# Expert-slot phase: one slot fewer, row-number copies on GpSimd, and store-paced row loads in the attention phase

A Trainium2 kernel in raw Bass, reviewed for correctness before it was run.

## The reference

~~~python
import numpy as np
import jax
import jax.numpy as jnp
def _softmax(x, axis=-1):
    return jax.nn.softmax(x, axis=axis)
def _gelu(x):
    return jax.nn.gelu(x, approximate=True)
def _silu(x):
    return jax.nn.silu(x)
def _sigmoid(x):
    return jax.nn.sigmoid(x)
def _layernorm(x, axis=-1, eps=1e-05):
    m = jnp.mean(x, axis=axis, keepdims=True)
    v = jnp.var(x, axis=axis, keepdims=True)
    return (x - m) / jnp.sqrt(v + eps)
def _scatter_add(tgt, idx, src, axis=0):
    return tgt.at[idx].add(src)
def _segment_sum(src, seg, n):
    return jax.ops.segment_sum(src, seg, n)
kernel_name = 'mk_xattn_ffn_d1_seqx_r8_f3c8b1'
def setup_inputs(seed: int=0):
    np.random.seed(seed)
    _w = jnp.asarray
    def _rec_inputs():
        import jax
        import jax.numpy as jnp
        _rk = jax.random.key(seed)
        x = -0.0002928 + 1 * jax.random.normal(jax.random.fold_in(_rk, 1), (64, 64, 256), jnp.float32)
        _lenS = 64 - jax.random.randint(jax.random.fold_in(_rk, 7), (64,), 0, max(1, 64 // 4) + 1, jnp.int32)
        _lenS2 = 64 - jax.random.randint(jax.random.fold_in(_rk, 8), (64,), 0, max(1, 64 // 4) + 1, jnp.int32)
        _ctx_2048P = jax.random.normal(jax.random.fold_in(_rk, 11), (64, 16, 256), jnp.float32)
        _ctx_2048c = jax.random.dirichlet(jax.random.fold_in(_rk, 511), 0.3 * jnp.ones((16,), jnp.float32), (64, 64))
        _ctx_2048t = jnp.einsum('bsk,bkd->bsd', _ctx_2048c, _ctx_2048P)
        _ctx_2048t = _ctx_2048t * jax.lax.rsqrt(jnp.mean(jnp.square(_ctx_2048t)) + 1e-12) * 0.953939
        ctx_2048 = -1.39393e-06 + 0.999914 * (_ctx_2048t + 0.3 * jax.random.normal(jax.random.fold_in(_rk, 611), (64, 64, 256), jnp.float32))
        return (x, ctx_2048)
    x, ctx_2048 = _rec_inputs()
    def _L0_xattn_setup():
        import math
        import jax, jax.numpy as jnp
        import numpy as np
        N_HEADS = 8
        CHANNELS = 64
        K_CH = CHANNELS // N_HEADS
        THETA = 10000.0
        def _rope_freqs(length, dim):
            inv_freq = 1.0 / THETA ** (jnp.arange(0, dim, 2, dtype=jnp.float32) / dim)
            f = jnp.arange(length, dtype=jnp.float32)[:, None] * inv_freq[None, :]
            return jnp.concatenate([f, f], axis=-1)
        def _apply_rotary(pos, t):
            half = t.shape[-1] // 2
            rot = jnp.concatenate([-t[..., half:], t[..., :half]], axis=-1)
            return t * jnp.cos(pos) + rot * jnp.sin(pos)
        def _proj(inp, W, b):
            return jnp.einsum('oc,bct->bot', W, inp) + b[None, :, None]
        key = jax.random.key(seed)
        ks = jax.random.split(key, 10)
        B, C, T = (4, CHANNELS, 256)
        bound = math.sqrt(6.0 / (C + C))
        def w(k):
            return jax.random.uniform(k, (C, C), jnp.float32, -bound, bound)
        return {'x': jax.random.normal(ks[0], (B, C, T), jnp.float32), 'c': jax.random.normal(ks[1], (B, C, T), jnp.float32), 'Wq': w(ks[2]), 'bq': jnp.zeros((C,), jnp.float32), 'Wk': w(ks[3]), 'bk': jnp.zeros((C,), jnp.float32), 'Wv': w(ks[4]), 'bv': jnp.zeros((C,), jnp.float32), 'Wo': w(ks[5]), 'bo': jnp.zeros((C,), jnp.float32)}
    _L0_xattn_all = _L0_xattn_setup()
    _L0_xattn_in = {k: v for k, v in _L0_xattn_all.items() if k in ('Wq', 'bq', 'Wk', 'bk', 'Wv', 'bv', 'Wo', 'bo')}
    del _L0_xattn_all
    def _L0_ffn_setup():
        import jax, jax.numpy as jnp
        import numpy as np
        TOPK = 2
        NORM_TOPK = True
        SCALE = 1.0
        EPS = 1e-09
        key = jax.random.key(seed)
        ks = jax.random.split(key, 9)
        h, i, E = (256, 128, 16)
        std = 0.02
        return {'x': jax.random.normal(ks[0], (1, 256, h), jnp.float32), 'Wr': jax.random.normal(ks[1], (E, h), jnp.float32) * std, 'bias': jnp.zeros((E,), jnp.float32), 'Wg': jax.random.normal(ks[2], (E, h, i), jnp.float32) * std, 'Wu': jax.random.normal(ks[3], (E, h, i), jnp.float32) * std, 'Wd': jax.random.normal(ks[4], (E, i, h), jnp.float32) * std, 'sWg': jax.random.normal(ks[5], (h, i), jnp.float32) * std, 'sWu': jax.random.normal(ks[6], (h, i), jnp.float32) * std, 'sWd': jax.random.normal(ks[7], (i, h), jnp.float32) * std}
    _L0_ffn_all = _L0_ffn_setup()
    _L0_ffn_in = {k: v for k, v in _L0_ffn_all.items() if k in ('Wr', 'bias', 'Wg', 'Wu', 'Wd', 'sWg', 'sWu', 'sWd')}
    del _L0_ffn_all
    return {'x': x, 'ctx_2048': ctx_2048, 'L0_xattn_Wq': _L0_xattn_in['Wq'], 'L0_xattn_bq': _L0_xattn_in['bq'], 'L0_xattn_Wk': _L0_xattn_in['Wk'], 'L0_xattn_bk': _L0_xattn_in['bk'], 'L0_xattn_Wv': _L0_xattn_in['Wv'], 'L0_xattn_bv': _L0_xattn_in['bv'], 'L0_xattn_Wo': _L0_xattn_in['Wo'], 'L0_xattn_bo': _L0_xattn_in['bo'], 'L0_ffn_Wr': _L0_ffn_in['Wr'], 'L0_ffn_bias': _L0_ffn_in['bias'], 'L0_ffn_Wg': _L0_ffn_in['Wg'], 'L0_ffn_Wu': _L0_ffn_in['Wu'], 'L0_ffn_Wd': _L0_ffn_in['Wd'], 'L0_ffn_sWg': _L0_ffn_in['sWg'], 'L0_ffn_sWu': _L0_ffn_in['sWu'], 'L0_ffn_sWd': _L0_ffn_in['sWd']}
def reference(x, ctx_2048, L0_xattn_Wq, L0_xattn_bq, L0_xattn_Wk, L0_xattn_bk, L0_xattn_Wv, L0_xattn_bv, L0_xattn_Wo, L0_xattn_bo, L0_ffn_Wr, L0_ffn_bias, L0_ffn_Wg, L0_ffn_Wu, L0_ffn_Wd, L0_ffn_sWg, L0_ffn_sWu, L0_ffn_sWd):
    import jax
    import jax.numpy as jnp
    def _L0_xattn_ref(x, c, Wq, bq, Wk, bk, Wv, bv, Wo, bo):
        import math
        import jax, jax.numpy as jnp
        import numpy as np
        N_HEADS = 8
        CHANNELS = 64
        K_CH = CHANNELS // N_HEADS
        THETA = 10000.0
        def _rope_freqs(length, dim):
            inv_freq = 1.0 / THETA ** (jnp.arange(0, dim, 2, dtype=jnp.float32) / dim)
            f = jnp.arange(length, dtype=jnp.float32)[:, None] * inv_freq[None, :]
            return jnp.concatenate([f, f], axis=-1)
        def _apply_rotary(pos, t):
            half = t.shape[-1] // 2
            rot = jnp.concatenate([-t[..., half:], t[..., :half]], axis=-1)
            return t * jnp.cos(pos) + rot * jnp.sin(pos)
        def _proj(inp, W, b):
            return jnp.einsum('oc,bct->bot', W, inp) + b[None, :, None]
        b, _, t_t = x.shape
        t_s = c.shape[2]
        q_emb = _rope_freqs(t_t, K_CH)
        k_emb = _rope_freqs(t_s, K_CH)
        def split_heads(t):
            return t.reshape(b, N_HEADS, K_CH, t.shape[2]).transpose(0, 1, 3, 2)
        q = split_heads(_proj(x, Wq, bq))
        k = split_heads(_proj(c, Wk, bk))
        v = split_heads(_proj(c, Wv, bv))
        q = _apply_rotary(q_emb, q)
        k = _apply_rotary(k_emb, k)
        scores = jnp.einsum('bhtc,bhsc->bhts', q, k) / math.sqrt(K_CH)
        p_attn = jax.nn.softmax(scores, axis=-1)
        out = jnp.einsum('bhts,bhsc->bhtc', p_attn, v)
        out = out.transpose(0, 1, 3, 2).reshape(b, N_HEADS * K_CH, t_t)
        return _proj(out, Wo, bo)
    def _L0_ffn_ref(x, Wr, bias, Wg, Wu, Wd, sWg, sWu, sWd):
        import jax, jax.numpy as jnp
        import numpy as np
        TOPK = 2
        NORM_TOPK = True
        SCALE = 1.0
        EPS = 1e-09
        b, s, h = x.shape
        E = Wr.shape[0]
        xt = x.reshape(b * s, h)
        logits = xt @ Wr.T + bias
        probs = jax.nn.softmax(logits, axis=-1)
        topk_val, topk_idx = jax.lax.top_k(probs, TOPK)
        if NORM_TOPK:
            w = topk_val / (jnp.sum(topk_val, axis=-1, keepdims=True) + EPS)
        else:
            w = topk_val
        w = w * SCALE
        g = jnp.einsum('th,ehi->tei', xt, Wg)
        u = jnp.einsum('th,ehi->tei', xt, Wu)
        y = jnp.einsum('tei,eih->teh', jax.nn.silu(g) * u, Wd)
        oh = jax.nn.one_hot(topk_idx, E, dtype=x.dtype)
        routed = jnp.einsum('tke,tk,teh->th', oh, w, y)
        shared = jax.nn.silu(xt @ sWg) * (xt @ sWu) @ sWd
        return (routed + shared).reshape(b, s, h)
    x = x + _L0_xattn_ref(_layernorm(x, axis=-1), ctx_2048, L0_xattn_Wq, L0_xattn_bq, L0_xattn_Wk, L0_xattn_bk, L0_xattn_Wv, L0_xattn_bv, L0_xattn_Wo, L0_xattn_bo)
    x = x + _L0_ffn_ref(_layernorm(x, axis=-1), L0_ffn_Wr, L0_ffn_bias, L0_ffn_Wg, L0_ffn_Wu, L0_ffn_Wd, L0_ffn_sWg, L0_ffn_sWu, L0_ffn_sWd)
    return x
_drawn_inputs = setup_inputs
def setup_inputs(seed=0):
    import zlib
    import numpy as np
    out = dict(_drawn_inputs(seed))
    spreads = {'L0_xattn_bq': (0.0, 0.1),
     'L0_xattn_bk': (0.0, 0.676),
     'L0_xattn_bv': (0.0, 0.389),
     'L0_xattn_bo': (0.0, 0.333),
     'L0_ffn_bias': (0.0, 0.8)}
    factors = {'L0_ffn_Wr': 7.57,
     'L0_ffn_Wg': 7.009,
     'L0_ffn_Wu': 6.93,
     'L0_ffn_Wd': 6.93,
     'L0_ffn_sWg': 5.048,
     'L0_ffn_sWu': 4.928,
     'L0_ffn_sWd': 4.959}
    for name, (base, spread) in spreads.items():
        noise = np.random.default_rng([zlib.crc32(name.encode()), seed]).standard_normal(out[name].shape)
        drawn = base * np.exp(spread * noise) if base else spread * noise
        out[name] = jnp.asarray(drawn.astype(out[name].dtype))
    for name, factor in factors.items():
        out[name] = (out[name] * factor).astype(out[name].dtype)
    return out
~~~

## The kernel before

This version passed the check below.

Parts that the change does not touch are left out, as marked.

~~~python
import itertools
from contextlib import ExitStack
import concourse.bass as bass
from concourse import mybir
ALU = mybir.AluOpType
ACT = mybir.ActivationFunctionType
AX = mybir.AxisListType
F32 = mybir.dt.float32
BF16 = mybir.dt.bfloat16
I32 = mybir.dt.int32
class Step:
    def __init__(self, r, i=None, turn=4):
        self.r, self.i, self.turn = r, i, turn
    def batch(self, off=0):
        return self.r + off if self.i is None else self.turn * self.i + (self.r + off)
    def pair(self, off=0):
        h = (self.r + off) // 2
        return h if self.i is None else self.turn // 2 * self.i + h
    def mod(self, n, off=0):
        return (self.r + off) % n
    def odd_pair(self, off=0):
        return (self.r + off) // 2 % 2
# ... lines 23 to 25 left out
    def pairs(self, off, per=1, add=0):
        v = per * ((self.r + off) // 2) + add
        return v if self.i is None else (self.turn // 2 * per) * self.i + v
    def turns(self, off, n, per, add=0):
        v = per * ((self.r + off) // n) + add
        return v if self.i is None else (self.turn // n * per) * self.i + v
# ... lines 32 to 40 left out
def xattn_moe(nc, x, ctx_in, w6, bias6, rope, ident_in, w_router, b_router, w_gu, w_down,
              shared_gu, shared_down, counts, below, out):
    NB, C, T = 64, 64, 256
    P = 128
    H, D = 8, 8
    ORDER = (0, 2, 4, 6, 1, 3, 5, 7)
    NP = NB // 2
    PARTS = 3
    KR = PARTS * PARTS * D
    MROW = 96
    SCALE = float(D) ** -0.5
    EPS = 1e-5
    E, I = 16, 128
    TT = NP
    NS = 80
    ROW = T + 4
    BIG = 1024.0
    REGION = 4224
    BLANK = E * REGION
    RING = 12
    GROUP = 4
    SIZES = (4,) * 7 + (2, 2)
    GROUPS = len(SIZES)
    W = GROUP * E
    NC = GROUPS * E
    def first_of(g):
        return sum(SIZES[:g])
    def ranked(g, ops):
        return 1 + sum(16 + n for n in SIZES[:g]) + ops
    def placed(g, k):
        return ranked(g, 12 + SIZES[g] + 2 * k + 2)
    EARLY = 28
    SPOTS = ((64, 3), (64, 5), (64, 7), (65, 3), (65, 6), (66, 3), (68, 1), (68, 4), (68, 6), (69, 1), (69, 4),
# ... lines 74 to 76 left out
    LATE_COPY = 28
    PLACED = [(8 * g + 17, 6) for g in range(6)] + [(61, 6), (66, 1), (69, 2)]
    slots = nc.dram_tensor("slots", (BLANK + P, ROW), F32, kind="Internal").ap()
    results = nc.dram_tensor("results", (2 * TT * P, T), F32, kind="Internal").ap()
    SLOTS = PARTS + 2 * PARTS - 1
    scratch = nc.dram_tensor("parts", (NB, SLOTS, C, T), BF16, kind="Internal").ap()
    with ExitStack() as stack:
        def sb(name, shape, dt=F32):
            return stack.enter_context(nc.sbuf_tensor(name, shape, dt))
        def psum(name):
            return stack.enter_context(nc.psum_tensor(name, [P, 512], F32))
        def sem(name):
            return stack.enter_context(nc.semaphore(name))
        X = sb("X", [P, NP, T])
# ... lines 91 to 109 left out
        QK = sb("QK", [P, 8, H, T], BF16)
        Q = [QK[:, i] for i in range(4)]
        K = [QK[:, 4 + i] for i in range(4)]
        M = sb("M", [P, 2, 2 * H])
# ... lines 114 to 116 left out
        V = [wide[:, 1024 * i:1024 * i + 1024].rearrange("p (s b h e) -> p s b h e", s=2, b=2, h=H) for i in range(2)]
        Pr = [sb(f"Pr{i}", [P, 2 * T]) for i in range(H)]
        Vcols = [wide[:, 1024 * i:1024 * i + 1024] for i in range(2)]
        O = sb("O", [P, T])
        rden = sb("rden", [P, 16])
        On = [sb(f"On{i}", [P, 2, P]) for i in range(2)]
        OT = sb("OT", [P, T])
        st2 = sb("st2", [P, 6])
        mv2 = sb("mv2", [P, 2, 2])
        vv = sb("vv", [P, 2, 4])
        newton = sb("newton", [P, 3])
        ring = sb("ring", [P, RING, ROW])
        xT_all = sb("xT_all", [P, TT, 2, P])
        xTs = [xn[:, i].rearrange("p (c n) -> p c n", c=2) for i in range(2)]
        blank = sb("blank", [P, ROW])[:]
        wr = sb("wr", [P, 2, E])
        wgu = QK[:].bitcast(F32).rearrange("p a h t -> p (a h t)").rearrange("p (e c i) -> p e c i", e=E, c=2)
        wd = sb("wd", [P, E, T])
        late = parts_sb[:].bitcast(F32)
        sgu = late[:, 0:512].rearrange("p (c i) -> p c i", c=2)
        sd = late[:, 512:768]
        cnt = sb("cnt", [P, E + TT + NS + E * E])
        low = sb("low", [P, 2, P])
        br = sb("br", [P, E])
        LG = sb("LG", [P, TT * E])
        route_sb = sb("route_sb", [P, 6, W])
        CU = sb("CU", [P, GROUPS + 1, W])
        GE, PA, PB, OH0, OH1, MM = [route_sb[:, i] for i in range(6)]
        ix = sb("ix", [P, 2, GROUP])[:]
        m1 = sb("m1", [P, 2, TT])[:]
        slot = sb("slot", [P, 2, TT], I32)
        small = sb("small", [P, 3, E])
        base, fill_at, ones = small[:, 0], small[:, 1].bitcast(I32), small[:, 2, 0:1]
        total, n_new, le, use = [sb(name, [P, NC]) for name in ("total", "n_new", "le", "use")]
        n_i = sb("n_i", [P, NC], I32)
        n_f, end, at_row = [sb(name, [P, NC + E]) for name in ("n_f", "end", "at_row")]
        slope, taken_by = sb("slope", [P, 2, NC]), sb("taken_by", [P, 2, NC])
        tab_f = sb("tab_f", [P, 4])
        tile_no = sb("tile_no", [P, 2])
        table = sb("table", [1, 2, P], I32)
        owner, first_row = table[:, 0], table[:, 1]
        prob = On[0][:, 0, :].rearrange("p (k n) -> p k n", n=TT)
        gate = On[1][:, 1, 0:2 * TT].rearrange("p (k n) -> p k n", n=TT)
        Lm, Le = Pr[4], Pr[5]
        own_gu = [Pr[6 + i][:].rearrange("p (c i) -> p c i", c=2) for i in range(2)]
        ids_out = sb("ids_out", [P, 8], mybir.dt.int32)
        xg = wide[:].rearrange("p (a t) -> p a t", a=8)
        sg = work[:, 0:2].rearrange("p a b t -> p a (b t)")
        aT = [work[:, 2 + i].rearrange("p b t -> p (b t)") for i in range(2)]
        ys = [Pr[n // 2][:, T * (n % 2):T * (n % 2) + T] for n in range(8)]
        pair_in = xT_all[:, 0:24].rearrange("p (m k n) c t -> p m k n (c t)", m=3, k=2, n=4)
        bank_s = [psum(f"bank_s{i}") for i in range(3)]
        bank_st = [psum(f"bank_st{i}") for i in range(2)]
        bank_o = psum("bank_o")
# ... lines 171 to 175 left out
        S_BANK = (taken[:H], taken[H:])
        S_BACK = [[next(d for d in range(1, 9) if taken[H * m + k - d] == taken[H * m + k]) for k in range(H)]
# ... lines 178 to 252 left out
        s_ssi = sem("s_ssi")
        s_sa = sem("s_sa")
        s_sd = sem("s_sd")
        s_sx = sem("s_sx")
        s_t = sem("s_t")
        s_te = sem("s_te")
        s_g = sem("s_g")
        s_si = sem("s_si")
        s_a = sem("s_a")
        s_d = sem("s_d")
        s_ye = sem("s_ye")
        s_comb = sem("s_comb")
        s_hs = sem("s_hs")
        s_second = sem("s_second")
        s_xg = [sem(f"s_xg{i}") for i in range(8)]
        s_put = [sem(f"s_put{i}") for i in range(8)]
        s_idc = sem("s_idc")
        s_y = [sem(f"s_y{i}") for i in range(3)]
        s_o = [sem(f"s_o{i}") for i in range(2)]
        FIRST, LAST = -8, 73
        DRAIN = 64
        LOOP = None
        def steps(eng, step, first=FIRST, loop=LOOP, last=LAST, turn=4):
            for b in range(first, loop[0] if loop else last):
                step(Step(b, None, turn))
            if not loop:
                return
            with eng.Fori(loop[0] // turn, loop[1] // turn) as i:
                for r in range(turn):
                    step(Step(r, i, turn))
            for b in range(loop[1], last):
                step(Step(b, None, turn))
        def implied(eng, at, sem_, value):
            if at.r < 16 or at.r >= NS:
                wait(eng, sem_, value)
        PAD = 64
        MINUS = -1.0058441162109375
        Qf, Kf = [q.bitcast(F32) for q in Q], [k.bitcast(F32) for k in K]
        def shared_tile(at, k):
            return SPOTS.index((at.r, k)) if (at.r, k) in SPOTS else -1
        def fill_rows(half, engine):
            _, rows = nc.values_load_multi_w_load_instructions(
                fill_at[0:1, E // 2 * half:E // 2 * (half + 1)], engines=[engine], min_val=0, max_val=BLANK - P,
                skip_runtime_bounds_check_because="a region's first row and a count of at most 4096")
            return rows
        def apart(eng):
            eng.wait_ge(s_w, 48)
        block = stack.enter_context(nc.Block())
        @block.sync
        def _(sp):
            def load_x(g):
                sp.dma_start(X[:, 4 * g:4 * g + 4, :],
                             x.rearrange("(n p) t -> p n t", p=P)[:, 4 * g:4 * g + 4, :]).then_inc(s_x[g], 16)
# ... lines 306 to 323 left out
            def weights(n):
# ... lines 325 to 328 left out
                if n == 1:
                    sp.dma_start(cnt[:], counts).then_inc(s_wr, 16)
                    sp.dma_start(low[:], below).then_inc(s_wr, 16)
                if n == 2:
# ... lines 333 to 346 left out
            def step(at):
# ... lines 348 to 352 left out
                if at.i is None and at.r == 60:
                    late_weights()
                if at.i is None and at.r == DRAIN:
                    expert_weights()
                if at.r % 2 == 0 and at.has(8):
# ... lines 358 to 367 left out
                if at.has(3):
                    batch = known(at.batch(3))
                    c = at.mod(4, 3)
                    q_written, k_written = known(at.turns(3, 4, 32, 32)), known(at.turns(3, 4, 64, 64))
                    used = known(at.value(8, 0))
                    alone(s_ptw[2 * at.odd_pair(3)], q_written)
                    alone(s_ptw[2 * at.odd_pair(3) + 1], k_written)
                    alone(s_ST, used)
                    src = scratch[bass.ds(batch, 1)].rearrange("a s c t -> (a s) (c t)")
                    for dst, slot, turn in ((Q[c], 0, 0), (K[c], PARTS, C * T)):
                        g = src[slot:slot + 1]
                        rows = [[H * T, PARTS * D], [turn, PARTS], [1, H * T]]
                        sp.dma_start(dst[0:KR].rearrange("r h t -> r (h t)"),
                                     bass.AP(tensor=g.tensor, offset=g.offset, ap=rows)).then_inc(s_stk[c], 16)
                if at.has(1):
                    alone(s_tme, at.value(1, 2))
                    c = at.mod(4, 1)
                    m = at.mod(2, 1)
                    sp.dma_start(Q[c][MROW:MROW + 2].rearrange("r h t -> r (h t)"), Mt[:, m, :]).then_inc(s_mr[m], 16)
                if at.has(5):
                    pair = known(at.pair(5))
                    alone(s_pt, at.value(1, 6))
                    n, qk_ = at.mod(4, 5), at.mod(2, 5)
                    dst = scratch.rearrange("(n b) s c t -> n b c s t", b=2)
                    for half in range(2):
                        to = dst[bass.ds(pair, 1), half:half + 1].rearrange("n b c s t -> (n b c) s t")
                        own = parts[C * half:C * half + C, at.odd_pair(5), qk_]
                        sp.dma_start(to[:, PARTS * qk_:PARTS * qk_ + PARTS], own).then_inc(s_ptw[n], 16)
                        if qk_:
                            sp.dma_start(to[:, 2 * PARTS:SLOTS], own[:, 0:PARTS - 1, :]).then_inc(s_ptw[n], 16)
# ... lines 398 to 401 left out
            def feed(at):
                if at.has(0, NS):
                    read = known(at.value(1, -7))
                    row = early[at.r] if at.i is None and at.r < 8 else nc.values_load(first_row[0:1, bass.ds(at.batch(), 1)], engines=[mybir.EngineType.SP],
                                         min_val=0, max_val=BLANK,
                                         skip_runtime_bounds_check_because="at most the blank tile's row by its minimum")
                    alone(s_idc, read)
                    sp.dma_start(xg[:, at.mod(8), :], slots[bass.ds(row, P), :]).then_inc(s_xg[at.mod(8)], 16)
            sp.wait_ge(s_owner, 1)
            _, early = nc.values_load_multi_w_load_instructions(
                first_row[0:1, 0:8], engines=[mybir.EngineType.SP], min_val=0, max_val=BLANK,
                skip_runtime_bounds_check_because="at most the blank tile's row by its minimum")
            sp.wait_ge(s_first, 16 * TT)
            sp.wait_ge(s_second, 16 * TT)
            sp.wait_ge(s_fill, 16 * (E + 1))
            sp.wait_ge(s_PV, 2 * NB)
            res = results[0:2 * TT * P].rearrange("(k g p n) t -> p g k n t", k=2, n=4, p=P)
            sp.wait_ge(s_sd, EARLY)
            put_rows = [0] * 8
            def gather(g):
                for i in range(8):
                    needed = (slots_for(g) - i + 7) // 8
                    if needed > put_rows[i]:
                        sp.wait_ge(s_put[i], 16 * needed)
                        put_rows[i] = needed
                if g >= 3:
                    sp.wait_ge(s_comb, first_of(g - 2))
                a = first_of(g) % 4
                for k in range(2):
                    sp.dma_start(pair_in[:, g % 3, k, 0:SIZES[g]],
                                 res[:, first_of(g) // 4, k, a:a + SIZES[g]]).then_inc(s_y[g % 3], 16)
            def put_out(g):
                first, end = first_of(g), first_of(g + 1)
                sp.wait_ge(s_comb, end)
                sp.dma_start(out.rearrange("(n p) t -> p n t", p=P)[:, first:end], X[:, first:end, :]).then_inc(s_o[g % 2], 16)
            for n in range(NS):
                if n >= 36 and n % 8 == 4:
                    gather(n // 8 - 4)
                if n >= 50 and n % 8 == 2:
                    put_out(n // 8 - 6)
# ... lines 442 to 449 left out
            for i in range(2):
                sp.wait_ge(s_o[i], 16 * ((GROUPS - i + 1) // 2))
        @block.gpsimd
        def _(pool):
            pieces = [(w[:], 0.0)]
            for i in range(2):
                pieces += [(V[i][:, :, :, :, 0:8], 0.0), (V[i][:, :, :, :, 9:32], 0.0), (V[i][:, :, :, :, 8:9], 1.0)]
            for n, (piece, fill) in enumerate(pieces):
                wait(pool, s_zero, n)
                nc.gpsimd.memset(piece, fill).then_inc(s_zero, 1)
            pool.wait_ge(s_zero, len(pieces))
            nc.gpsimd.memset(blank, 0.0).then_inc(s_blank, 1)
            pool.wait_ge(s_blank, 1)
            nc.gpsimd.iota(blank[:, T:T + 1].bitcast(mybir.dt.int32), pattern=[[0, 1]], base=2 * TT * P,
                           channel_multiplier=1).then_inc(s_blank, 1)
            pool.wait_ge(s_blank, 2)
            nc.gpsimd.memset(ring[:, :, T + 1:ROW], 0.0).then_inc(s_id, 1)
            nc.gpsimd.iota(tile_no[:, 0:1].bitcast(I32), pattern=[[0, 1]], base=0,
                           channel_multiplier=1).then_inc(s_const, 1)
            numbered = [1]
            STORES = {}
            for g in range(5):
                for k in range(2):
                    STORES[8 * g + 19 + 4 * k] = [("number", g, k, 0, 0), ("store", g, k, 4 * g, 4 * g + 2)]
                    STORES[8 * g + 21 + 4 * k] = [("store", g, k, 4 * g + 2, 4 * g + 4)]
            STORES[59] = [("number", 5, 0, 0, 0), ("store", 5, 0, 20, 22)]
            STORES[60] = [("store", 5, 0, 22, 24)]
            STORES[62] = [("number", 5, 1, 0, 0), ("store", 5, 1, 20, 22)]
            STORES[63] = [("store", 5, 1, 22, 24), ("number", 6, 0, 0, 0), ("store", 6, 0, 24, 26)]
            STORES[64] = [("store", 6, 0, 26, 28)]
            STORES[65] = [("number", 7, 0, 0, 0), ("number", 7, 1, 0, 0), ("number", 6, 1, 0, 0), ("store", 6, 1, 24, 28)]
            STORES[67] = [("store", 7, 0, 28, 30), ("store", 7, 1, 28, 30)]
            def number(g, k):
                first = GROUP * g % RING
                if GROUP * g < LATE_COPY:
                    wait(pool, (s_second, s_first)[k], 16 * GROUP * (g - 2 if k == 0 else g + 1))
                else:
                    first = (first + GROUP * k) % RING
                    wait(pool, s_second, 16 * GROUP * (g - 2 + k))
                nc.gpsimd.iota(ring[:, first:first + GROUP, T:T + 1].bitcast(I32), pattern=[[1, GROUP], [0, 1]],
                               base=TT * P * k + GROUP * P * g, channel_multiplier=GROUP).then_inc(s_id, 1)
                numbered[0] += 1
                pool.wait_ge(s_id, numbered[0])
            def scatter(g, k, first, end):
                pool.wait_ge(s_rt, placed(g, k))
                if k == 1 and first >= LATE_COPY:
                    pool.wait_ge(s_xc, (end - LATE_COPY) // 2)
                for n in range(first, end):
                    row = (n + GROUP * k if n >= LATE_COPY else n) % RING
                    pool.indirect_dma_start(
                        out=slots, out_offset=bass.IndirectOffsetOnAxis(ap=slot[:, k, n:n + 1], axis=0),
                        in_=ring[:, row, :], in_offset=None).then_inc((s_first, s_second)[k], 16)
            def step(at):
                if at.r % 2 == 0 and at.has(-4):
                    p = at.odd_pair(-4)
                    y, t = vv[:, p, 3:4], newton[:, 0:1]
                    if at.pair(-4) % GROUP == 0:
                        wait(pool, s_second, 16 * (at.pair(-4) - RING + GROUP))
                    wait(pool, s_guess, at.pairs(-4, add=1))
                    nc.gpsimd.tensor_tensor(y, vv[:, p, 0:1], newton[:, 1:2], ALU.pow).then_inc(s_nw, 1)
                    wait(pool, s_nw, at.pairs(-4, 3, 1))
                    nc.gpsimd.tensor_tensor(t, mv2[:, p, 0:1], y, ALU.mult).then_inc(s_nw, 1)
                    wait(pool, s_nw, at.pairs(-4, 3, 2))
                    nc.gpsimd.tensor_tensor(vv[:, p, 0:1], newton[:, 2:3], t, ALU.subtract).then_inc(s_nw, 1)
                for what, g, k, first, end in STORES.get(at.r, ()):
                    if what == "number":
                        number(g, k)
                    else:
                        scatter(g, k, first, end)
                if at.has(6):
                    p, h = at.odd_pair(6), at.mod(2)
                    wait(pool, s_rope, at.value(1, 7))
                    wait(pool, s_pt, at.value(1, 5))
                    nc.gpsimd.tensor_tensor(qk[:, h], rc[:, h], rs[:, h], ALU.add).then_inc(s_qk, 1)
                    wait(pool, s_ptw[at.mod(4, 6)], at.turns(6, 4, 64 if h else 32))
                    nc.gpsimd.tensor_tensor(parts[:, p, h, 0, :], rc[:, h], rs[:, h], ALU.add).then_inc(s_p1, 1)
                    wait(pool, s_p1, at.value(1, 7))
                    nc.gpsimd.tensor_tensor(rest[:, h], qk[:, h], parts[:, p, h, 0, :], ALU.subtract).then_inc(s_r1, 1)
                    nc.gpsimd.tensor_tensor(parts[:, p, h, 1, :], qk[:, h], parts[:, p, h, 0, :],
                                            ALU.subtract).then_inc(s_p2, 1)
                if at.has(2):
                    c = at.mod(2)
                    wait(pool, s_red, at.value(8, 24))
                    wait(pool, s_TM, at.value(1, 1))
                    nc.gpsimd.tensor_tensor(Mb[:, c, 0, :], M[:, c, :], newton[:, 2:3].to_broadcast([P, 2 * H]),
                                            ALU.subtract).then_inc(s_hi, 1)
                    wait(pool, s_hi, at.value(1, 3))
                    nc.gpsimd.tensor_tensor(Mb[:, c, 1, :], M[:, c, :], Mb[:, c, 0, :],
                                            ALU.subtract).then_inc(s_msp, 1)
                if at.has(6):
                    p, h = at.odd_pair(6), at.mod(2)
                    wait(pool, s_p2, at.value(1, 7))
                    nc.gpsimd.tensor_tensor(parts[:, p, h, 2, :], rest[:, h], parts[:, p, h, 1, :],
                                            ALU.subtract).then_inc(s_pt, 1)
            steps(pool, step)
            for k in range(2):
                scatter(8, k, 30, 32)
            def put(at):
                if at.has(-2, NS):
                    wait(pool, s_ye, at.value(1, -1))
                    pool.indirect_dma_start(
                        out=results, out_offset=bass.IndirectOffsetOnAxis(
                            ap=ids_out[:, at.mod(8, -2):at.mod(8, -2) + 1], axis=0),
                        in_=ys[at.mod(8, -2)], in_offset=None,
                        bounds_check=2 * TT * P - 1, oob_is_err=False).then_inc(s_put[at.mod(8, -2)], 16)
            steps(pool, put, 0, None, NS + 2)
        @block.scalar
        def _(act):
            act.wait_ge(s_mv1, 4)
            nc.scalar.activation(std1[:, 0:4], mv1[:, 0:4, 1], ACT.Sqrt, bias=eps[:, 0:1]).then_inc(s_std1, 1)
            fills = []
            def shared_silu(n):
                wait(act, s_sa, n - 1)
                wait(act, s_sg, n + 1)
                nc.scalar.activation(sg[:, n % 2, 0:I], up_bank[n % 2][:, 0:I], ACT.Silu).then_inc(s_ssi, 1)
            def step(at):
# ... lines 566 to 573 left out
                for k in range(H):
# ... lines 575 to 600 left out
                    if k == 2 and at.has(1):
                        m = at.mod(2, 1)
                        wait(act, s_TM, at.value(1, 2))
                        wait(act, s_mr[m], at.turns(1, 2, 16))
                        nc.scalar.activation(Mt[:, m, :], bank_a[:].bitcast(BF16)[0:4 * H, 0:P], ACT.Copy).then_inc(s_tme, 1)
                    if k == 2 and at.has(-1):
# ... lines 607 to 623 left out
                    n = shared_tile(at, k)
                    if 0 <= n < EARLY:
                        shared_silu(n)
                    if (at.r, k) == (69, 7):
# ... lines 628 to 637 left out
            def own_weights(n):
                if n % 8 == 0:
                    experts.extend(nc.values_load_multi_w_load_instructions(
                        owner[0:1, n:n + 8], engines=[mybir.EngineType.Activation], min_val=0, max_val=E - 1,
                        skip_runtime_bounds_check_because="a sum of steps that return to 0, at most E - 1")[1])
                wait(act, s_g, n - 1)
                nc.scalar.activation(own_gu[n % 2], wgu[:, bass.ds(experts[n], 1), :, :].rearrange("p a c i -> p (a c) i"),
# ... lines 645 to 648 left out
            def tile(at, n, base):
                if at.has(0, n):
                    implied(act, at, s_g, at.value(1, base - 1))
                    wait(act, s_t, at.value(1, base + 1))
                    nc.scalar.activation(xTs[at.mod(2)][:], tile_bank[at.mod(2)][:, 0:2 * P]
                                         .rearrange("p (c n) -> p c n", c=2), ACT.Copy).then_inc(s_te, 1)
                if at.has(-1, n):
                    if at.i is None and at.r == 1:
                        act.wait_ge(s_sa, EARLY)
                    implied(act, at, s_a, at.value(1, base - 2))
                    wait(act, s_g, at.value(1, base))
                    nc.scalar.activation(sg[:, at.mod(2, -1), 0:I], up_bank[at.mod(2, -1)][:, 0:I],
                                         ACT.Silu).then_inc(s_si, 1)
                if at.has(1, n):
                    own_weights(at.r + 1)
            steps(act, lambda at: tile(at, NS, 0), 0, None, NS + 1)
            act.wait_ge(s_a, NS)
            for n in range(EARLY, TT):
                shared_silu(n)
        @block.vector
        def _(dve):
# ... lines 670 to 701 left out
            def by_expert(t):
                return t[:].rearrange("p (n e) -> p n e", e=E)
            def over_experts(v, n=TT):
                return v.rearrange("p (n o) -> p n o", o=1).to_broadcast([P, n, E])
            def numbers(size):
                return cnt[:, 0:E].rearrange("p (o e) -> p o e", o=1).to_broadcast([P, size, E])
            def by_group(v):
                return v.rearrange("p (g e) -> p g e", e=E)
            def in_groups(v):
                return v.rearrange("p (o e) -> p o e", o=1).to_broadcast([P, GROUPS, E])
            def constants():
# ... lines 713 to 718 left out
                nc.vector.memset(CU[:, 0, 0:E], 0.0).then_inc(s_const, 1)
                nc.vector.tensor_scalar(base, cnt[:, 0:E], 1024.0, float(REGION), ALU.add, ALU.mult).then_inc(s_const, 1)
                dve.wait_ge(s_const, 3)
                nc.vector.tensor_copy(tile_no[:, 1:2], tile_no[:, 0:1].bitcast(I32))
                nc.vector.tensor_copy(CU[0:1, 0, 0:E], base[0:1]).then_inc(s_rt, 1)
            def route(g, n):
# ... lines 725 to 762 left out
            DUE = {(60, 3): (6, range(0, 2)), (60, 5): (6, range(2, 4)), (60, 6): (6, range(4, 6)),
# ... lines 764 to 769 left out
            SPREAD = {(0, 6): (0,), (0, 7): (1,), (1, 0): (2,), (1, 1): (3,), (1, 6): (4,), (1, 7): (5,),
# ... lines 771 to 779 left out
            def shared_products(n, first, end):
                if first <= n - 1 < end:
                    j = n - 1
                    wait(dve, s_sd, j - 1)
                    wait(dve, s_ssi, j + 1)
                    nc.vector.tensor_tensor(aT[j % 2][:, 0:P], sg[:, j % 2, 0:I], up_bank[j % 2][:, I:2 * I],
                                            ALU.mult).then_inc(s_sa, 1)
                if first <= n - 3 < end:
                    j = n - 3
                    wait(dve, s_sd, j + 1)
                    nc.vector.tensor_tensor(X[:, j, :], X[:, j, :], down_bank[j % 2][:, 0:T],
                                            ALU.add).then_inc(s_sx, 1)
# ... lines 792 to 829 left out
            TABLES = {(69, 5): (0, 1, 2, 3), (69, 7): (4, 5, 6), (70, 1): (7, 8, 9), (70, 3): (10, 11, 12)}
            rest_of_pairs = {-6: (4, 6), -5: (6, 14), -4: (14, 23), -3: (23, NP)}
            def step(at):
                for k in range(H):
# ... lines 834 to 893 left out
                    n = shared_tile(at, k)
                    shared_products(n, 0, EARLY)
                    g, ops = due(at, k)
                    for n in ops:
# ... lines 898 to 910 left out
                    stats(*rest_of_pairs[at.r])
                if at.i is None and at.r == 0:
                    scales(4, NP)
            steps(dve, step)
            def product(at, n, base):
                if at.has(-1, n):
                    if at.i is None and at.r == 1:
                        dve.wait_ge(s_sd, EARLY)
                    implied(dve, at, s_d, at.value(1, base - 2))
                    wait(dve, s_si, at.value(1, base))
                    nc.vector.tensor_tensor(aT[at.mod(2, -1)][:, 0:P], sg[:, at.mod(2, -1), 0:I],
                                            up_bank[at.mod(2, -1)][:, I:2 * I], ALU.mult).then_inc(s_a, 1)
            def slot_products(at):
                product(at, NS, 0)
                if at.has(-1, NS):
                    wait(dve, s_put[at.mod(8, -1)], at.turns(-1, 8, 16))
                    nc.vector.tensor_copy(ids_out[:, at.mod(8, -1):at.mod(8, -1) + 1],
                                          xg[:, at.mod(8, -1), T:T + 1].bitcast(I32)).then_inc(s_idc, 1)
                if at.has(-2, NS):
                    wait(dve, s_d, at.value(1, -1))
                    implied(dve, at, s_put[at.mod(8, -4)], at.turns(-2, 8, 16))
                    nc.vector.tensor_copy(ys[at.mod(8, -2)], down_bank[at.mod(2)][:, 0:T]).then_inc(s_ye, 1)
            def gates(n):
                dve.wait_ge(s_ex, 3)
                if n == 0:
                    then(nc.vector.tensor_reduce(prob[:, 2, :], by_expert(Le), AX.X, ALU.add))
                if n == 1:
                    then(nc.vector.reciprocal(prob[:, 3, :], prob[:, 2, :]))
                if n == 2:
                    then(nc.vector.tensor_tensor(prob[:, 1, :], prob[:, 0, :], prob[:, 3, :], ALU.mult))
                if n == 3:
                    then(nc.vector.scalar_tensor_tensor(prob[:, 2, :], prob[:, 3, :], 1e-9, prob[:, 1, :], ALU.add, ALU.add))
                if n == 4:
                    then(nc.vector.reciprocal(prob[:, 0, :], prob[:, 2, :]))
                if n == 5:
                    nc.vector.tensor_tensor(gate[:, 0, :], prob[:, 3, :], prob[:, 0, :], ALU.mult)
                    then(nc.vector.tensor_tensor(gate[:, 1, :], prob[:, 1, :], prob[:, 0, :], ALU.mult))
            def combine(g, j):
                k, n = j // SIZES[g], j % SIZES[g]
                p = first_of(g) + n
                if j == 0:
                    dve.wait_ge(s_y[g % 3], 32 * (g // 3 + 1))
                    dve.wait_ge(s_sx, first_of(g + 1))
                if k == 1:
                    dve.wait_ge(s_hs, p + 1)
                nc.vector.scalar_tensor_tensor(X[:, p, :], pair_in[:, g % 3, k, n, :], gate[:, k, p:p + 1], X[:, p, :],
                                               ALU.mult, ALU.add).then_inc((s_hs, s_comb)[k], 1)
            def step_of_slots(at):
                slot_products(at)
                if 12 <= at.r < 18:
                    gates(at.r - 12)
                g, j = (at.r - 33) // 8, (at.r - 33) % 8
                if 0 <= g < 6:
                    combine(g, j)
                if at.r >= 81 and g == 6:
                    for j in range(2 * (at.r - 81), 2 * (at.r - 80)):
                        combine(g, j)
            steps(dve, step_of_slots, 0, None, NS + 2)
            dve.wait_ge(s_d, NS)
            for j in range(2, 8):
                combine(6, j)
            for n in range(EARLY + 1, TT + 3):
                shared_products(n, EARLY, TT)
            for g in range(7, GROUPS):
                for j in range(2 * SIZES[g]):
                    combine(g, j)
        @block.tensor
        def _(pe):
            pe.wait_ge(s_wd, 32)
            pe.wait_ge(s_w, 48)
            nc.tensor.matmul(bank_a[:, 0:1], w[:, 5, :], bias[:, 5:6], start=True, stop=True).then_inc(s_bo, 1)
            pe.wait_ge(s_beff, 1)
            def held(at, bank, main):
                for sem_, value, most in ((main,) if at.i is not None else (main, *readers(at, bank))):
# ... lines 985 to 994 left out
            def shared_matmuls(n, first, end):
# ... lines 996 to 1003 left out
                if first <= n - 2 < end:
# ... lines 1005 to 1007 left out
                    nc.tensor.matmul(down_bank[j % 2][:, 0:T], aT[j % 2][:, 0:P], sd[:],
                                     start=True, stop=True).then_inc(s_sd, 1)
            def values(at, group):
                off = -group
# ... lines 1012 to 1024 left out
            def step(at):
                even = at.r % 2 == 0
                for k in range(H):
# ... lines 1028 to 1038 left out
                    if k == 4 and at.has(6):
# ... lines 1040 to 1043 left out
                        else:
                            wait(pe, s_ck[p], at.turns(5, 4, 16, 16))
                            held(at, bank_b, (s_x2, at.pairs(-3, add=1), NP))
                        source = xn if even else ctx_k
# ... lines 1048 to 1100 left out
                    if even and k == 7 and at.has(2):
                        p = at.odd_pair(2)
                        wait(pe, s_cv[p], at.turns(2, 4, 16, 16))
                        held(at, bank_a, (s_On, at.value(1, 0), NB))
                        if at.i is None:
# ... lines 1106 to 1137 left out
                    if n == 0:
                        pe.wait_ge(s_late, 32)
                        pe.wait_ge(s_exp, H * NB)
                        pe.wait_ge(s_red, H * NB)
                    shared_matmuls(n, 0, EARLY)
            pe.wait_ge(s_bo, 2)
            pe.wait_ge(s_zero, 7)
            steps(pe, step)
            pe.wait_ge(s_owner, 1)
            def tile(at, n, base, load, gate_up, down):
                if at.has(0, n):
# ... lines 1149 to 1151 left out
                    for c in range(2):
                        last = nc.tensor.transpose(tile_bank[at.mod(2)][:, P * c:P * c + P],
                                                   rows_[:, P * c:P * c + P], ident[:])
                    last.then_inc(s_t, 1)
                if at.has(-1, n):
                    m = at.mod(2, -1)
                    implied(pe, at, s_te, at.value(1, base))
                    implied(pe, at, s_a, at.value(1, base - 2))
                    if at.i is None and at.r == 1:
                        pe.wait_ge(s_sa, EARLY)
                    weights = gate_up(at)
                    for u in range(2):
# ... lines 1164 to 1167 left out
                if at.has(-2, n):
                    m = at.mod(2, -2)
                    if at.i is None and at.r == 2:
                        pe.wait_ge(s_sx, EARLY)
                        pe.wait_ge(s_wx, 16 * 4)
                    implied(pe, at, s_ye, at.value(1, base - 3))
                    weights = down(at)
                    wait(pe, s_a, at.value(1, base - 1))
# ... lines 1176 to 1178 left out
            def slot_rows(at):
                wait(pe, s_xg[at.mod(8)], at.turns(0, 8, 16, 16))
                return xg[:, at.mod(8), :]
            def slot_gate_up(at):
                wait(pe, s_own, at.value(1, 0))
# ... lines 1184 to 1191 left out
            def expert_of(at, off):
# ... lines 1193 to 1196 left out
                return e
            steps(pe, lambda at: tile(at, NS, 0, slot_rows, slot_gate_up, slot_down), 0, None, NS + 2)
            pe.wait_ge(s_a, NS)
            for n in range(EARLY, TT + 2):
                if n == EARLY + 2:
                    pe.wait_ge(s_ye, NS)
                shared_matmuls(n, EARLY, TT)
def kernel(**inputs):
    import numpy as np
    import concourse.bacc as bacc
    from concourse.bass_utils import run_bass_kernel_spmd as run
    H, D, T = 8, 8, 256
# ... lines 1209 to 1219 left out
    ang = np.arange(T, dtype=np.float32)[None, :] * np.tile(freq, 2)[:, None]
    sign = np.where(np.arange(D) < D // 2, -1.0, 1.0).astype(np.float32)[:, None]
    one = np.stack([np.cos(ang), np.sin(ang) * sign], axis=1).astype(np.float32)
    rope = np.tile(np.repeat(one, H, axis=0), (2, 1, 1))
    arrays = {"x_dram": x, "ctx_dram": ctx, "w6": np.ascontiguousarray(w6),
              "bias6": np.ascontiguousarray(np.tile(b6, (2, 1))), "rope": np.ascontiguousarray(rope),
              "ident_dram": np.eye(128, dtype=np.float32)}
    m = {n: np.asarray(inputs["L0_ffn_" + n]) for n in ("Wr", "bias", "Wg", "Wu", "Wd", "sWg", "sWu", "sWd")}
    E, P = 16, 128
# ... lines 1229 to 1231 left out
    arrays |= {
        "w_router": np.ascontiguousarray(m["Wr"].T), "b_router": np.tile(m["bias"][None], (P, 1)),
        "w_gu": np.concatenate([m["Wg"], m["Wu"]], axis=2), "w_down": np.ascontiguousarray(m["Wd"]),
        "s_gu": np.concatenate([m["sWg"], m["sWu"]], axis=1), "s_down": np.ascontiguousarray(m["sWd"]),
        "counts": np.tile(counts, (P, 1)), "below": below,
    }
    nc = bacc.Bacc("TRN2", target_bir_lowering=False, num_devices=1)
    args = [nc.dram_tensor(n, a.shape, mybir.dt.from_np(a.dtype), kind="ExternalInput").ap() for n, a in arrays.items()]
    out = nc.dram_tensor("out", (4096, T), F32, kind="ExternalOutput").ap()
# ... lines 1241 to 1244 left out
~~~

## The change

The change trims the expert loop from 80 to 79 slots, because 8192 routed rows over 16 experts can fill at most 79 tiles of 128. It moves the copy of each slot's result row numbers from the Vector engine to GpSimd, which also issues the scatter that uses them. In the attention phase the sync queue now lets GpSimd issue its token stores before the next maximum-row load. The sync queue's wait for the early shared-expert tiles moves to the first gather, so that slot loads can start earlier.

~~~diff
--- before.py
+++ after.py
@@ -51,9 +51,10 @@
     SCALE = float(D) ** -0.5
     EPS = 1e-5
     E, I = 16, 128
     TT = NP
-    NS = 80
+    NS = 79
+    SLOT_NUMBERS = 80
     ROW = T + 4
     BIG = 1024.0
     REGION = 4224
     BLANK = E * REGION
@@ -134,9 +135,9 @@
         wd = sb("wd", [P, E, T])
         late = parts_sb[:].bitcast(F32)
         sgu = late[:, 0:512].rearrange("p (c i) -> p c i", c=2)
         sd = late[:, 512:768]
-        cnt = sb("cnt", [P, E + TT + NS + E * E])
+        cnt = sb("cnt", [P, E + TT + SLOT_NUMBERS + E * E])
         low = sb("low", [P, 2, P])
         br = sb("br", [P, E])
         LG = sb("LG", [P, TT * E])
         route_sb = sb("route_sb", [P, 6, W])
@@ -152,8 +153,9 @@
         n_f, end, at_row = [sb(name, [P, NC + E]) for name in ("n_f", "end", "at_row")]
         slope, taken_by = sb("slope", [P, 2, NC]), sb("taken_by", [P, 2, NC])
         tab_f = sb("tab_f", [P, 4])
         tile_no = sb("tile_no", [P, 2])
+        stored = sb("stored", [1, 1])[:]
         table = sb("table", [1, 2, P], I32)
         owner, first_row = table[:, 0], table[:, 1]
         prob = On[0][:, 0, :].rearrange("p (k n) -> p k n", n=TT)
         gate = On[1][:, 1, 0:2 * TT].rearrange("p (k n) -> p k n", n=TT)
@@ -263,8 +265,9 @@
         s_ye = sem("s_ye")
         s_comb = sem("s_comb")
         s_hs = sem("s_hs")
         s_second = sem("s_second")
+        s_stored = sem("s_stored")
         s_xg = [sem(f"s_xg{i}") for i in range(8)]
         s_put = [sem(f"s_put{i}") for i in range(8)]
         s_idc = sem("s_idc")
         s_y = [sem(f"s_y{i}") for i in range(3)]
@@ -287,8 +290,22 @@
                 wait(eng, sem_, value)
         PAD = 64
         MINUS = -1.0058441162109375
         Qf, Kf = [q.bitcast(F32) for q in Q], [k.bitcast(F32) for k in K]
+        STORES = {}
+        for g in range(5):
+            for k in range(2):
+                STORES[8 * g + 19 + 4 * k] = [("number", g, k, 0, 0), ("store", g, k, 4 * g, 4 * g + 2)]
+                STORES[8 * g + 21 + 4 * k] = [("store", g, k, 4 * g + 2, 4 * g + 4)]
+        STORES[59] = [("number", 5, 0, 0, 0), ("store", 5, 0, 20, 22)]
+        STORES[60] = [("store", 5, 0, 22, 24)]
+        STORES[62] = [("number", 5, 1, 0, 0), ("store", 5, 1, 20, 22)]
+        STORES[63] = [("store", 5, 1, 22, 24), ("number", 6, 0, 0, 0), ("store", 6, 0, 24, 26)]
+        STORES[64] = [("store", 6, 0, 26, 28)]
+        STORES[65] = [("number", 7, 0, 0, 0), ("number", 7, 1, 0, 0), ("number", 6, 1, 0, 0), ("store", 6, 1, 24, 28)]
+        STORES[67] = [("store", 7, 0, 28, 30), ("store", 7, 1, 28, 30)]
+        def held_by_stores(r):
+            return sum(any(what == "store" for what, *_ in STORES[q]) for q in STORES if q <= r)
         def shared_tile(at, k):
             return SPOTS.index((at.r, k)) if (at.r, k) in SPOTS else -1
         def fill_rows(half, engine):
             _, rows = nc.values_load_multi_w_load_instructions(
@@ -379,8 +396,10 @@
                         rows = [[H * T, PARTS * D], [turn, PARTS], [1, H * T]]
                         sp.dma_start(dst[0:KR].rearrange("r h t -> r (h t)"),
                                      bass.AP(tensor=g.tensor, offset=g.offset, ap=rows)).then_inc(s_stk[c], 16)
                 if at.has(1):
+                    if at.r in STORES and at.r < DRAIN:
+                        sp.wait_ge(s_stored, held_by_stores(at.r))
                     alone(s_tme, at.value(1, 2))
                     c = at.mod(4, 1)
                     m = at.mod(2, 1)
                     sp.dma_start(Q[c][MROW:MROW + 2].rearrange("r h t -> r (h t)"), Mt[:, m, :]).then_inc(s_mr[m], 16)
@@ -415,16 +434,17 @@
             sp.wait_ge(s_second, 16 * TT)
             sp.wait_ge(s_fill, 16 * (E + 1))
             sp.wait_ge(s_PV, 2 * NB)
             res = results[0:2 * TT * P].rearrange("(k g p n) t -> p g k n t", k=2, n=4, p=P)
-            sp.wait_ge(s_sd, EARLY)
             put_rows = [0] * 8
             def gather(g):
                 for i in range(8):
                     needed = (slots_for(g) - i + 7) // 8
                     if needed > put_rows[i]:
                         sp.wait_ge(s_put[i], 16 * needed)
                         put_rows[i] = needed
+                if g == 0:
+                    sp.wait_ge(s_sd, EARLY)
                 if g >= 3:
                     sp.wait_ge(s_comb, first_of(g - 2))
                 a = first_of(g) % 4
                 for k in range(2):
@@ -466,20 +486,8 @@
             nc.gpsimd.memset(ring[:, :, T + 1:ROW], 0.0).then_inc(s_id, 1)
             nc.gpsimd.iota(tile_no[:, 0:1].bitcast(I32), pattern=[[0, 1]], base=0,
                            channel_multiplier=1).then_inc(s_const, 1)
             numbered = [1]
-            STORES = {}
-            for g in range(5):
-                for k in range(2):
-                    STORES[8 * g + 19 + 4 * k] = [("number", g, k, 0, 0), ("store", g, k, 4 * g, 4 * g + 2)]
-                    STORES[8 * g + 21 + 4 * k] = [("store", g, k, 4 * g + 2, 4 * g + 4)]
-            STORES[59] = [("number", 5, 0, 0, 0), ("store", 5, 0, 20, 22)]
-            STORES[60] = [("store", 5, 0, 22, 24)]
-            STORES[62] = [("number", 5, 1, 0, 0), ("store", 5, 1, 20, 22)]
-            STORES[63] = [("store", 5, 1, 22, 24), ("number", 6, 0, 0, 0), ("store", 6, 0, 24, 26)]
-            STORES[64] = [("store", 6, 0, 26, 28)]
-            STORES[65] = [("number", 7, 0, 0, 0), ("number", 7, 1, 0, 0), ("number", 6, 1, 0, 0), ("store", 6, 1, 24, 28)]
-            STORES[67] = [("store", 7, 0, 28, 30), ("store", 7, 1, 28, 30)]
             def number(g, k):
                 first = GROUP * g % RING
                 if GROUP * g < LATE_COPY:
                     wait(pool, (s_second, s_first)[k], 16 * GROUP * (g - 2 if k == 0 else g + 1))
@@ -515,8 +523,10 @@
                     if what == "number":
                         number(g, k)
                     else:
                         scatter(g, k, first, end)
+                if at.r in STORES and at.r < DRAIN:
+                    nc.gpsimd.memset(stored, 0.0).then_inc(s_stored, 1)
                 if at.has(6):
                     p, h = at.odd_pair(6), at.mod(2)
                     wait(pool, s_rope, at.value(1, 7))
                     wait(pool, s_pt, at.value(1, 5))
@@ -544,10 +554,17 @@
             steps(pool, step)
             for k in range(2):
                 scatter(8, k, 30, 32)
             def put(at):
+                if at.has(0, NS):
+                    wait(pool, s_xg[at.mod(8)], at.turns(0, 8, 16, 16))
+                    wait(pool, s_put[at.mod(8)], at.turns(0, 8, 16))
+                    wait(pool, s_t, at.value(1, 1))
+                    nc.gpsimd.tensor_copy(ids_out[:, at.mod(8):at.mod(8) + 1],
+                                          xg[:, at.mod(8), T:T + 1].bitcast(I32)).then_inc(s_idc, 1)
                 if at.has(-2, NS):
                     wait(pool, s_ye, at.value(1, -1))
+                    wait(pool, s_idc, at.value(1, -1))
                     pool.indirect_dma_start(
                         out=results, out_offset=bass.IndirectOffsetOnAxis(
                             ap=ids_out[:, at.mod(8, -2):at.mod(8, -2) + 1], axis=0),
                         in_=ys[at.mod(8, -2)], in_offset=None,
@@ -921,15 +938,11 @@
                     nc.vector.tensor_tensor(aT[at.mod(2, -1)][:, 0:P], sg[:, at.mod(2, -1), 0:I],
                                             up_bank[at.mod(2, -1)][:, I:2 * I], ALU.mult).then_inc(s_a, 1)
             def slot_products(at):
                 product(at, NS, 0)
-                if at.has(-1, NS):
-                    wait(dve, s_put[at.mod(8, -1)], at.turns(-1, 8, 16))
-                    nc.vector.tensor_copy(ids_out[:, at.mod(8, -1):at.mod(8, -1) + 1],
-                                          xg[:, at.mod(8, -1), T:T + 1].bitcast(I32)).then_inc(s_idc, 1)
                 if at.has(-2, NS):
                     wait(dve, s_d, at.value(1, -1))
-                    implied(dve, at, s_put[at.mod(8, -4)], at.turns(-2, 8, 16))
+                    wait(dve, s_put[at.mod(8, -2)], at.turns(-2, 8, 16))
                     nc.vector.tensor_copy(ys[at.mod(8, -2)], down_bank[at.mod(2)][:, 0:T]).then_inc(s_ye, 1)
             def gates(n):
                 dve.wait_ge(s_ex, 3)
                 if n == 0:
@@ -961,14 +974,11 @@
                     gates(at.r - 12)
                 g, j = (at.r - 33) // 8, (at.r - 33) % 8
                 if 0 <= g < 6:
                     combine(g, j)
-                if at.r >= 81 and g == 6:
-                    for j in range(2 * (at.r - 81), 2 * (at.r - 80)):
-                        combine(g, j)
             steps(dve, step_of_slots, 0, None, NS + 2)
             dve.wait_ge(s_d, NS)
-            for j in range(2, 8):
+            for j in range(8):
                 combine(6, j)
             for n in range(EARLY + 1, TT + 3):
                 shared_products(n, EARLY, TT)
             for g in range(7, GROUPS):
~~~

## The check

The check is the build for the chip, then a run in the instruction-level simulator with its race detector on. The run must end, and the outputs must be finite and agree with the reference within bounds. The ways it can end:

A. it passes
B. a data race: two accesses to the same memory (SBUF, PSUM or DRAM) that nothing orders, a PSUM bank conflict among them
C. a semaphore race: a wait that different increments can meet, or an increment or clear that is not ordered with a wait and can change what the wait sees
D. deadlock or hang: instructions wait on each other for ever, whether the build finds the cycle, the simulator stops, or the run times out
E. NaN or inf turns up in an output or on the way
F. wrong values: finite, but they differ from the reference by more than the check allows
G. a read of memory that was never written or still holds another tile's data, or an access out of bounds
H. the build refuses the kernel: no space, an operand or instruction that the hardware rules do not allow, or a check of the builder such as low-precision accumulation
I. the chip stops the program with an error

## The review, before the run

**Row numbers (`ids_out`, `xg`, `s_idc`).** This is the largest move.
- RAW: the copy of slot r waits `s_xg[r%8]` for 16·(r//8)+16, which is its own load.
- WAR on `ids_out`: it waits `s_put[r%8]` for 16·(r//8), so the scatter of slot r-8 has landed.
- WAR on `xg`: SP refills after `s_idc >= r-7`, so slot r-8 has been copied. That copy waited `s_t >= r-7`, so PE's transposes of slot r-8 are finished too. Both readers are covered.
- The scatter of slot r-2 waits `s_idc >= r-1`. The Trainium skill ("GPSIMD Engine Reference") says consecutive Pool instructions are no barrier between cores, and this wait supplies one.
- The Vector increment of `s_idc` is removed, so one engine drives it. Its final value is 79, and the largest wait is 79 at r=80.
- The row numbers are int32 and at most 8319, so the copy is exact.

**`ys`.** Vector writes slot r-2 after `s_put[(r-2)%8] >= 16*((r-2)//8)`, so the scatter of slot r-10 has finished. This wait is now explicit for every slot. Each `s_put[i]` has one DMA in flight, because the copy eight slots later waits for the previous one.

**Cycles in the slot loop.** Pool step r needs PE's transpose of slot r. That needs SP feed r, which needs Pool step r-8. Vector step r needs Pool step r-8. At combine(5), Vector stops at r=73 for the gather SP issues at n=76. SP must first feed slot 75, needing `s_idc >= 68`. Pool reaches its step-74 copy with `ye` through slot 71, so SP proceeds.

**NS = 79.** The sum of ceil(n_e/128) with total 8192 is at most 64+15 = 79.
- `own_weights` covers slots 0 to 78, and the owner table has 128 entries.
- combine(5) ends at r=80, the last step. combine(6) runs whole afterwards.
- Two possible out-of-view uses matter. `slots_for(8)` must be at most 79: a value of 80 would wait for `s_put[7] >= 160`, while slots 7 to 71 give only 144. Any slice of `cnt` beginning at `E + TT + NS` would shift by one column. The new `SLOT_NUMBERS` keeps the tile's width and suggests those uses were reviewed.

**`s_stored`.** Every key of `STORES` holds a store, so `held_by_stores(r)` equals the number of increments through step r. There are 20 keys up to 57, then 59, 60, 62 and 63: 24 increments. SP's last wait is at r=62 for 23, because `at.has(1)` fails at 63.
- Could SP step r and Pool step r wait on each other? In that step, before its memset, Pool waits for `s_rt`, completions of its own stores and computes and, on even steps, `s_guess`. These concern older batches. SP's `at.has(3)` loads come before the new wait. Group 5's routing finishes before `(60, 3)` starts group 6.
- Repeated memsets of `stored` are separated by Pool waits on later instructions of its own: `s_hi` or `s_p1`, and `s_id` inside `number(6, 0)` between 62 and 63. The existing `rest` read also relies on Pool's in-order completion, through `s_p2`.

**The moved `s_sd` wait.** It protects `pair_in`, which aliases `xT_all[:, 0:24]`, from the early shared matmuls. `gather(0)` is the first writer and now holds the wait. Feeds write only `xg`, guarded by `s_PV >= 2 * NB`. PE loses nothing by seeing `s_xg` sooner, since `s_sd` is its own semaphore and it has already passed the waits behind it. The r==1 and r==2 guards on shared banks remain.

**The rest.** `STORES` at the outer scope is visible to both engines. One [1, 1] tile and one semaphore are added. No arithmetic changes beyond the position of combine(6); order within each row of `X` is unchanged.

**Least trusted:** the sync queue's wait on `s_stored` inside the attention pipeline, together with the possible out-of-view uses of the slot count.

A 83%, B 4%, C 1%, D 7%, E 0.5%, F 2.5%, G 0.5%, H 1%, I 0.5%

Forecast: A

## The result

The version passed the check. It also gave the right result on a Trainium2 chip.

## An earlier try

An earlier version of this change failed with a data race:

~~~text
RaceCondition: Single-core race (core 0)
WRITE(Pr0) without proper synchronization with prior op READ(Pr0) that updates s_put0 to 32, but this WRITE only waited on s_put0 >= 16. The prior op is SDMA packets on SWDGE queue 0 (qPoolDynamic) engines 0,1,2,3,4,5,6,7,8,9,10,11,12,13,14,15 (#72 on engine 0).
Prior Instruction I-3353 :  PL DMACopy out=[dt.float32@results_set:[[256, 8192], [1, 256]]] in=[dt.float32@Pr0_set:[[512, 128], [1, 256]], dt.int32@ids_out_set:[[8, 128], [1, 1]], R[Pool_val_8191_3351]] queue=qPoolDynamic mode=Copy oob_is_err=False cce_op=AluOpType.bypass single_packet=False ant_dge_precooked=False  update:S[s_put0]+=16
Current Instruction I-10196 : DVE TensorCopy wait:S[s_d]>=17 out=[dt.float32@Pr0_set:[[512, 128], [1, 256]]] in=[dt.float32@bank_s0_set:[[512, 128], [1, 256]]]  update:S[s_ye]++1
~~~

From that version to this one:

~~~diff
--- before.py
+++ after.py
@@ -935,19 +935,19 @@
                         dve.wait_ge(s_sd, EARLY)
                     implied(dve, at, s_d, at.value(1, base - 2))
                     wait(dve, s_si, at.value(1, base))
                     nc.vector.tensor_tensor(aT[at.mod(2, -1)][:, 0:P], sg[:, at.mod(2, -1), 0:I],
                                             up_bank[at.mod(2, -1)][:, I:2 * I], ALU.mult).then_inc(s_a, 1)
             def slot_products(at):
                 product(at, NS, 0)
                 if at.has(-2, NS):
                     wait(dve, s_d, at.value(1, -1))
-                    implied(dve, at, s_put[at.mod(8, -4)], at.turns(-2, 8, 16))
+                    wait(dve, s_put[at.mod(8, -2)], at.turns(-2, 8, 16))
                     nc.vector.tensor_copy(ys[at.mod(8, -2)], down_bank[at.mod(2)][:, 0:T]).then_inc(s_ye, 1)
             def gates(n):
                 dve.wait_ge(s_ex, 3)
                 if n == 0:
                     then(nc.vector.tensor_reduce(prob[:, 2, :], by_expert(Le), AX.X, ALU.add))
                 if n == 1:
                     then(nc.vector.reciprocal(prob[:, 3, :], prob[:, 2, :]))
                 if n == 2:
                     then(nc.vector.tensor_tensor(prob[:, 1, :], prob[:, 0, :], prob[:, 3, :], ALU.mult))
~~~

## Which parts matter

Each of these was run through the same check:

- the change without its part at lines 419 to 427 (from `sp.wait_ge(s_sd, EARLY)`) of the kernel before: passed the check
- the change without its part at lines 470 to 519 (from `STORES = {}`) of the kernel before: deadlocked ("DeadlockException: Deadlock detected! / simulate(): machine quiescent with 7 timeline(s) still parked — deadlock: /   core 0 I-12859: parked on SemWait { wait: SyncWait { sync_type: semaphore, id: 125, ant_name: Some("s_mr0"), wait_mode: sem_ge_imm, wait_value: Some(176), wait_reg: None }, receive_overhead_ns: 12 }")
- the change without its part at lines 548 to 970 (from `if at.has(-2, NS):`) of the kernel before: failed with a data race ("RaceCondition: Single-core race (core 0) / READ(xT_all) without proper synchronization with prior op WRITE(xT_all) that updates s_y0 to 80, but this READ only waited on s_y0 >= 64. The prior op is SDMA packets on HWDGE queue of SP (qSPDynamicHW) engines 0,1,2,3,4,5,6,7,8,9,10,11,12,13,14,15 (#584 on engine 0). / Prior Instruction I-1782 :  SP DMACopy wait:S[s_comb]>=16 out=[dt.float32@xT_all_set:[[8192, 128], [1, 1024]]] in=[dt.float32@results_set+786432:[[1024, 128], [1, 1024]]] queue=qSPDynamicHW mode=Copy oob_is_err=True cce_op=AluOpType.bypass single")

## Why

**`ys` against its scatter.** The scatter of slot n reads `ys[n % 8]`, and Vector rewrites that tile for slot n+8. In the kernel before, Vector's copy into `ids_out` ran one step earlier and waited `s_put[at.mod(8, -1)]` for `at.turns(-1, 8, 16)`. That wait happened to cover the `ys` write as well. The `implied(...)` line next to the write names `at.mod(8, -4)`, another semaphore, and `implied` emits nothing for trips 16 to NS-1.

Moving the copy to GpSimd took the covering wait away, and the earlier try shows the result. The racing write waits `s_d>=17`. Since `at.value(1, -1)` is r-1, this is r = 18, slot 16, `ys[0]`, which lies in `Pr0`. It needs `s_put0 >= 32`, that is, slot 8's scatter landed. Vector had only waited for 16, which `implied` gave at r = 12, where `at.mod(8, -4)` is 0.

At r = 10 the wrong index still did no harm. It waits `s_put[6]`, and GpSimd issues slot 6's scatter in step 8, after its own wait on `s_put[0] >= 16`. The version that passes waits `s_put[at.mod(8, -2)]` for `at.turns(-2, 8, 16)` on every trip. At r = 18 that is `s_put[0] >= 32`.

**combine(6).** With NS = 79, `steps(dve, step_of_slots, 0, None, NS + 2)` ends at r = 80. The old branch `at.r >= 81` would never run, and the old tail started at j = 2. But j = 0 carries `dve.wait_ge(s_y[g % 3], 32 * (g // 3 + 1))`, which is `s_y0 >= 96` for g = 6. Vector would hold only the 64 from g = 3.

The run without lines 548 to 970 raced exactly there: the prior write took `s_y0` to 80 and waited `s_comb>=16`, which is `first_of(4)`, so it is gather(6) with k = 0. The skipped j = 0 and 1 would also have left out two contributions and two increments of `s_hs`, so that the wait for `s_hs >= 27` at j = 6 could not be met (the run stopped before that). `for j in range(8)` restores both.

**`s_stored`.** In code order, SP at r = 19 waits `s_stored >= 1` before it loads `Mt` for batch 20. That load is the eleventh for an even batch, so it would take `s_mr0` to 176. GpSimd's memset, first emitted in its step 19, is the only instruction that increments it. Without lines 470 to 519 the memset is gone, SP stops there, and a timeline parks on `s_mr0` at 176, as the tool reports. The text does not name that timeline's engine.

With the memset the counts agree: 24 increments, and the last SP wait asks for 23 at r = 62.

**`ids_out` and `xg`.** GpSimd's copy waits for the load, for slot r-8's scatter and for `s_t >= r+1`. SP refills `xg` only after `s_idc >= r-7`, so both readers of the old row are done. The scatter waits `s_idc >= r-1`. Dropping any one of these waits was not run.

**The `s_sd` wait.** The run without lines 419 to 427 passed, so its old place passes the check too. Its new place in `gather(0)` still precedes the first write of `pair_in`. Removing it altogether was not run.

**Slot count.** The sum of ceil(n_e/128), with total 8192 over 16 experts, is at most floor((8192 + 16·127)/128) = 79. Other routings than the check's were not run. The definition of `slots_for` is in lines left out; the passing run covers it for its inputs only.

## On a chip

The version also gave the right result on a Trainium2 chip. The Trainium skill ("GPSIMD Engine Reference") says that a GpSimd instruction can read stale bytes in partitions that another Q7 core wrote in the instruction before, unless it waits on that instruction's semaphore; in the code `wait(pool, s_idc, at.value(1, -1))` stands between the row-number copy and the scatter. Nothing shown tells how close the chip run came to any of these orderings.

## The review in hindsight

The forecast was right. The deciding step was the `ys` paragraph: it worked out that Vector's write of slot r-2 waits `s_put[(r-2)%8] >= 16*((r-2)//8)`, so slot r-10's scatter has landed. That is exactly the ordering whose absence failed the earlier try.

The paragraph calls the wait "now explicit" but does not say what had supplied it: the removed Vector copy's wait one step earlier. It also does not note that the replaced `implied` line named another semaphore and emitted nothing from r = 16 to NS-1. This is a gap in the account; the conclusion stands.

The combine(6) line, "combine(5) ends at r=80, the last step. combine(6) runs whole afterwards", matches the reason the run without that part raced. The `s_stored` count of 24 against 23 also holds, and that handshake was the right kind of place to distrust: without its increment the kernel deadlocks.

## What to carry to other kernels

When an instruction moves to another engine, list every wait it carried and ask which later instructions on the old engine depended on those waits; here the `ys` write at r = 18 lost its order with the scatter of slot 8. Treat a helper that skips waits as "implied" as a claim to be proved again whenever its neighbours change. When a trip count shrinks, find the code tied to the last trips by number, and check that the first iteration of any shifted tail still executes the semaphore wait. For a new handshake, count the increments and the waits from the same table and check that the increment is really emitted.
